# A change to a kernel

A Trainium2 kernel in raw Bass. Each change is traced through the code before it is run; then its result is given, and at the end why.

## The inputs

From the reference program:

~~~python
kernel_name = 'mk_lm_tower_d1_tok_ids256_r4_76e77f'
~~~

The reference program's inputs, by name, type and shape:

~~~text
x: int32 [32, 256]
L0_tok_emb: float32 [64, 128]
L0_tok_pos: float32 [8, 128]
L0_tok_lw1: float32 [128, 256]
L0_tok_lb1: float32 [256]
L0_tok_lw2: float32 [256, 128]
L0_tok_lb2: float32 [128]
L0_tok_lln_g: float32 [128]
L0_tok_lln_b: float32 [128]
L0_tok_pool_w: float32 [128, 128]
L0_tok_pool_b: float32 [128]
L0_tok_msg_w1: float32 [256, 128]
L0_tok_msg_b1: float32 [128]
L0_tok_msg_w2: float32 [128, 128]
L0_tok_msg_b2: float32 [128]
L0_tok_upd_w1: float32 [256, 128]
L0_tok_upd_b1: float32 [128]
L0_tok_upd_w2: float32 [128, 128]
L0_tok_upd_b2: float32 [128]
L0_tok_mln_g: float32 [128]
L0_tok_mln_b: float32 [128]
L0_tok_bc_w: float32 [128, 128]
L0_tok_bc_b: float32 [128]
L0_tok_fln_g: float32 [128]
L0_tok_fln_b: float32 [128]
L0_tok_head_w: float32 [128, 64]
L0_attn_w_qkv: float32 [64, 192]
L0_attn_w_proj: float32 [64, 64]
L0_attn_b_proj: float32 [64]
L0_attn_slopes: float32 [8]
L0_ffn_Wr: float32 [64, 8]
L0_ffn_W1s: float32 [64, 256]
L0_ffn_b1s: float32 [256]
L0_ffn_W2s: float32 [256, 64]
L0_ffn_b2s: float32 [64]
L0_ffn_W1p: float32 [8, 64, 256]
L0_ffn_b1p: float32 [8, 256]
L0_ffn_W2p: float32 [8, 256, 64]
L0_ffn_b2p: float32 [8, 64]
~~~

## The kernel

This version passes the check below. Parts that the changes do not touch are left out, as marked.

~~~python
from contextlib import ExitStack
import concourse.bass as bass
from concourse import mybir
from concourse.alu_op_type import AluOpType as ALU
ACT = mybir.ActivationFunctionType
F32 = mybir.dt.float32
F16 = mybir.dt.float16
BF16 = mybir.dt.bfloat16
I32 = mybir.dt.int32
AX_X = mybir.AxisListType.X
P = 128
VOCAB, POS, DT, ROUNDS, WIN = 64, 8, 128, 3, 4
NB, SEQ = 32, 256
CPB = SEQ // POS
NCHUNK = NB * CPB
HALF = NCHUNK // 2
HB = HALF // CPB
# ... lines 18 to 23 left out
WARM = 8
# ... lines 25 to 27 left out
NQ = NCHUNK // P
QT = P * POS
TAB = DT + D
TABP = TAB + DT
C_ID, C_CEN, C_DIFF, C_CAUS, C_II, C_BLK = 0, 128, 256, 384, 512, 576
C_THR, C_LOW, C_COL, C_INV, C_NEGC, C_END = 640, 648, 712, 720, 752, 880
# ... lines 34 to 38 left out
class Steps:
    def __init__(self, eng, sem):
        self.eng, self.sem, self.origin, self.k = eng, sem, 0, 0
    def step(self, ins):
        ins.then_inc(self.sem, 1)
        self.k += 1
    def settle(self):
        self.eng.wait_ge(self.sem, self.origin + self.k)
# ... lines 47 to 51 left out
        assert self.k == self.per, ("steps in the loop's body", self.k)
        self.origin, self.k = self.start + times * self.per, 0
def build(nc, ids, emb, pos, consts, towerw, towerb, updb2, attnw, bproj, slopes, w1, b1, w2, b2, out):
    mask_rows = nc.dram_tensor("mask_rows", [NQ, E * POS, P], F32).ap()
    out_v = out.rearrange("b (j c) d -> (b j) (c d)", c=POS)
    with ExitStack() as ctx:
        def sb(name, shape, dt=F32):
# ... lines 59 to 64 stand in the diff
        identh = sb("identh", [P, P], F16)
        pair_sum = sb("pair_sum", [P, D], F16)
        tw = sb("tw", [P, T_END])
        tb = sb("tb", [P, B_END])
        updb2_bc = sb("updb2_bc", [P, DT])
        bproj_bc = sb("bproj_bc", [P, D])
        slope_bc = sb("slope_bc", [P, H])
# ... lines 72 to 83 left out
        slab2 = sb("slab2", [P, POS * NCHUNK // 2])
        onehot = slab2[:, :].bitcast(BF16).rearrange("p (c n) -> p c n", c=POS)
        embt = sb("embt", [P, DT])
        postab = sb("postab", [P, 4, DT])
        htab = sb("htab", [P, 4, DT])
        table = sb("table", [P, POS, TABP], BF16)
        table3 = sb("table3", [P, POS, TABP], BF16)
        bcparts = sb("bcparts", [P, 3, NQ, TAB], BF16)
        rt = sb("rt", [P, TAB])
        bx = sb("bx", [P, TAB])
# ... lines 94 to 96 left out
        hT = sb("hT", [P, 2, HALF])
        slab = sb("slab", [P, 10240])
        w1_raw = slab[:, 10240 - NT1 * P:10240]
        pre = slab[:, 0:2 * (WIN + 1) * HALF].rearrange("p (f d n) -> p f d n", f=2, d=WIN + 1)
        slab3 = sb("slab3", [P, 12 * HALF])
        def part3(k, n, dt=F32):
            x = slab3[:, k * HALF:(k + n) * HALF]
            return x if dt is F32 else x.bitcast(dt)
        lnT, g1 = part3(0, 1), part3(1, 2).rearrange("p (f n) -> p f n", f=2)
        xt = part3(3, 1).rearrange("p (t n) -> p t n", t=4)
        locd = part3(4, 2).rearrange("p (c k v) -> p c k v", c=POS, k=2)
        locdb = part3(6, 2).rearrange("p (c k v) -> p c k v", c=POS, k=2)
        tab_top = sb("tab_top", [P, 2, TABP], BF16)
        tab_rest = slab[:, 6 * NCHUNK:6 * NCHUNK + 2 * TABP].rearrange("p (k n) -> p k n", k=2)
        a_sb = part3(8, 2).rearrange("p (f n) -> p f n", f=2)
        msum = part3(10, 2).rearrange("p (f n) -> p f n", f=2)
# ... lines 113 to 119 stand in the diff
        gring = slab[:, 0:GR * QT].rearrange("p (s n) -> p s n", s=GR)
        mb = slab[:, GR * QT:GR * QT + 4 * QT].rearrange("p (s n) -> p s n", s=4)
        h_res = sb("h_res", [P, NQ * POS * D])
        xs1 = sb("xs1", [P, QT], F16)
        xs2 = sb("xs2", [P, NQ * QT], F16)
        u_sb = part3(3, 1).rearrange("p (c n) -> p c n", c=POS)
# ... lines 126 to 129 left out
        q32 = slab[:, 4 * QT:5 * QT].bitcast(F16).rearrange("p (g n) -> p g n", g=2)
        k32 = slab[:, 5 * QT:6 * QT].bitcast(F16).rearrange("p (g n) -> p g n", g=2)
# ... lines 132 to 137 left out
        probs = slab[:, 0:4 * QT].rearrange("p (s j n) -> p s j n", s=2, j=4)
# ... lines 139 to 142 left out
        st = {n: sb(f"st_{n}", [P, POS, 6]) for n in ("t", "u", "f", "a", "c")}
        stx = {n: sb(f"stx_{n}", [P, 6, POS]) for n in ("t", "u", "f", "a", "c")}
        rstd = {n: sb(f"rstd_{n}", [P, POS]) for n in ("t", "u", "f", "a", "c")}
# ... lines 146 to 162 left out
        def s(name):
            if name not in SEMS:
                SEMS[name] = ctx.enter_context(nc.semaphore(name))
            return SEMS[name]
        block = ctx.enter_context(nc.Block())
        @block.sync
        def _(sp):
# ... lines 170 to 175 left out
            for k in range(4):
                if k >= 3:
                    sp.wait_ge(s("onehot_ready"), k - 2)
                sp.dma_start(ids_stage[:, k % 3, :],
                             ids[2 * k * NCHUNK:2 * (k + 1) * NCHUNK].partition_broadcast(P)
# ... lines 181 to 188 left out
            with sp.Fori(0, NQ) as q:
                sp.wait_ge(s("mT_ready"), q + 1)
                sp.dma_start(mask_rows[bass.ds(q, 1)].rearrange("q r p -> (q r) p"), mT[:, :]
                             ).then_inc(s("m_stored"), 16)
            def load_masks(q, free):
                sp.wait_ge(s("m_stored"), q * 16 + 16)
                for pr in range(E // 2):
                    if free is not None:
                        sp.wait_ge(s("m_used"), free + pr)
                    for k in range(2):
                        e = 2 * pr + k
                        sp.dma_start(
                            mb[64 * k:64 * k + 64, pr:pr + 1, :],
                            mask_rows[bass.ds(q, 1), e * POS:(e + 1) * POS, :].rearrange("q r p -> q (r p)")
# ... lines 203 to 209 left out
        def _(pe):
            def mm(o, lhsT, rhs, start=True, stop=True):
                return nc.tensor.matmul(o, lhsT, rhs, start=start, stop=stop, skip_group_check=True)
# ... lines 213 to 232 left out
            mm(PS[:, 4, 128:128 + D], tw[:, T_BCT:T_BCT + P], rt[:, DT:TAB]).then_inc(s("bx_mm"), 1)
            pe.wait_ge(s("locb_ready"), 1)
            pe.wait_ge(s("bx_ready"), 1)
            for c in range(POS + 2):
                bank = 5 + c % 3
                if c < POS:
                    if c >= 3:
                        pe.wait_ge(s("tab_mid"), c - 2)
                    mm(PS[:, bank, 0:TAB], locdb[:, c, :, :], rt[:, :])
                    mm(PS[:, bank, TAB:TABP], locd[:, c, :, :], tw[:, T_PW:T_PW + P]).then_inc(s("tab_mm"), 1)
                if c >= 2:
                    b = c - 2
                    if b % 2 == 0:
                        pe.wait_ge(s("onehot_ready"), b // 2 + 1)
                    pe.wait_ge(s("tab_ready"), b + 1)
                    for f in range(2):
                        oh = onehot[:, b, f * HALF:(f + 1) * HALF]
                        mm(PS[:, 4 * f, :], table[:, b, TAB:TABP], oh, start=b == 0, stop=False)
# ... lines 251 to 256 stand in the diff
                mm(PS[:, 4 * f, :], tw[:, T_MA:T_MA + P], hT[:, f, :]).then_inc(s(f"t_ab{f}"), 1)
            def keep_warm(bank, n):
                for _ in range(n):
                    mm(PS[:, bank, :], identb[:, :], onehot[:, 0, 0:HALF])
            t_first(0, 1)
            pe.wait_ge(s("top_ready"), 1)
            pe.wait_ge(s("ld_rows"), 32)
            for w in range(2 * ROUNDS + 1):
                x, y, rx, ry = w % 2, (w + 1) % 2, w // 2, (w - 1) // 2
                if w >= 1:
                    pe.wait_ge(s(f"t_gu{y}"), ry + 1)
# ... lines 268 to 270 left out
                    i.then_inc(s(f"t_r{y}"), 1)
                if w < 2 * ROUNDS:
                    if w == 1:
                        pe.wait_ge(s("h_ready1"), 1)
                    mm(PS[:, 4 * x + 3, :], tw[:, T_UA:T_UA + P], hT[:, x, :], start=True, stop=False)
                    pe.wait_ge(s(f"t_a{x}"), rx + 1)
                    mm(PS[:, 4 * x, :], top_row[:, :],
# ... lines 278 to 285 stand in the diff
                    i.then_inc(s(f"t_T{y}"), 1)
                if w + 1 < 2 * ROUNDS:
                    t_first(y, (w + 1) // 2 + 1)
# ... lines 289 to 317 stand in the diff
                for c in range(POS):
                    i = nc.tensor.transpose(psT16[:, c * P:(c + 1) * P], xhl[:, c, :], identh[:, :])
                i.then_inc(s("a_T"), 1)
            def c_transposes(q):
                pe.wait_ge(s("c_lo"), q + 1)
                pe.wait_ge(s("c_hi"), q + 1)
# ... lines 324 to 326 left out
            def c_router(q):
                pe.wait_ge(s("xs2_ready"), q + 1)
                for c in range(POS):
                    x = xs2[:, bass.ds(q * QT + c * P, P)]
# ... lines 331 to 337 left out
            def b_queries_keys(q, uses):
                for u in uses:
# ... lines 340 to 342 left out
                    elif not isinstance(q, int) or q > 0:
# ... lines 344 to 348 left out
            def b_values(q):
                pe.wait_ge(s("a_ucopy"), q * 4 + 8 if not isinstance(q, int) else min(q * 4 + 8, 4 * NQ))
                for n in range(8):
                    o = PS[:, BANK_Q, n * D:(n + 1) * D]
# ... lines 353 to 356 left out
                for b in range(4):
                    o = PS[:, BANK_A, b * D:(b + 1) * D]
# ... lines 359 to 366 left out
            def b_state(q):
                pe.wait_ge(s("ktok_ready"), q + 1)
                pe.wait_ge(s("vdec_ready"), q + 1)
                for b in range(4):
                    i = mm(PS[0:D, BANK_A, 256 + b * D:256 + (b + 1) * D], ktok[:, b, :], vdec[:, b, :])
                i.then_inc(s("kv_mm"), 1)
            def b_scores(q, n):
                b = n // 2
                for j in (2 * (n % 2), 2 * (n % 2) + 1):
                    if not isinstance(q, int) or 16 * q + 4 * b + j - 3 > 0:
# ... lines 377 to 407 left out
            def quad(q, has_n, has_a, has_c):
                pe.wait_ge(s("qk_split"), q * 8 + 8)
                for n in range(8):
# ... lines 411 to 418 left out
                    if n == 1 and has_a:
                        a_rows(q + 2, 0, ("sbd_ready", q + 1))
                        a_rows(q + 2, 1, ("vdec_ready", q + 1))
# ... lines 422 to 429 left out
                    if n in (3, 4) and has_a:
                        a_rows(q + 2, n - 1, None)
# ... lines 432 to 439 left out
                    b_values(q + 1)
                if has_c:
                    pe.wait_ge(s("r_log"), q)
                    c_mask_transpose(q - 1)
                b_project(q)
                if has_n:
# ... lines 446 to 458 stand in the diff
            b_queries_keys(0, range(8))
            b_values(0)
            b_chunk_queries(0)
            quad(0, True, True, False)
            with pe.Fori(1, NQ - 2) as q:
                quad(q, True, True, True)
# ... lines 465 to 467 left out
            def l1(q, t):
                if not isinstance(q, int) or q > 0 or t >= 2:
                    pe.wait_ge(s("gelu_done"), q * NT1 + t - 1)
                for w, first in ((w1_hi, True), (w1_lo, False)):
                    for half in range(2):
                        i = mm(PS[:, 2 * (t % 2) + half, :], w[:, t, :],
                               xs2[:, bass.ds(q * QT + half * 512, 512)], start=first, stop=not first)
                i.then_inc(s("l1_done"), 1)
            def l2(q, u):
# ... lines 477 to 479 left out
                banks = BANK_Q - 2 * (unit % 2)
                if first:
                    need = {0: 0, 1: -1, 2: 1, 3: 2, 4: 3}[unit]
                    if not isinstance(q, int) or 5 * q + need > 0:
                        pe.wait_ge(s("y_used"), q * 5 + need)
                    if unit == 2 and (not isinstance(q, int) or q > 0):
# ... lines 486 to 492 left out
            def fold(q):
                pe.wait_ge(s("ylo_ready"), q + 1)
                for c in range(POS):
                    o = PS[:, BANK_Q, c * D:(c + 1) * D]
# ... lines 497 to 499 left out
            def ffn(q, has_fold, has_next):
                for u in range(NT1 // 2):
# ... lines 502 to 504 left out
                    elif has_next:
# ... lines 506 to 543 left out
        def _(act):
            def a(o, i, f=ACT.Identity, **kw):
                return nc.scalar.activation(o, i, f, **kw)
            act.dma_start(cst[:, :], consts).then_inc(s("ld_cst"), 16)
            act.dma_start(slope_bc[:, :], slopes.partition_broadcast(P)).then_inc(s("ld_slope"), 16)
            act.dma_start(slope_col[:, :], bass.AP(tensor=slopes.tensor, offset=slopes.offset,
# ... lines 550 to 557 left out
            a(kdec[:, :], slope_row[:, :, :], ACT.Exp, scale=cst[:, C_COL + 4:C_COL + 5]).then_inc(s("kdec_ready"), 1)
# ... lines 559 to 566 left out
            a(locd[:, :, :, :], PS[:, 3, :].rearrange("p (c o v) -> p c o v", o=1, v=VOCAB)
              .broadcast_to([P, POS, 2, VOCAB]), bias=tb[:, B_L2:B_L2 + 1]).then_inc(s("loc_ready"), 1)
            act.wait_ge(s("ghc"), 1)
            a(rt[:, DT:TAB], PS[:, 4, 0:D]).then_inc(s("rt_ready"), 1)
# ... lines 571 to 574 left out
            a(bx[:, DT:TAB], PS[:, 4, 128:128 + D]).then_inc(s("bx_ready"), 1)
            for c in range(POS):
                act.wait_ge(s("tab_mm"), c + 1)
                if c >= 2:
                    act.wait_ge(s("tab_mid"), c - 1)
                a(tab_top[:, c % 2, :], PS[:, 5 + c % 3, 0:TABP], ACT.Copy).then_inc(s("tab_hi"), 1)
            for f in range(2):
# ... lines 582 to 590 stand in the diff
                if w >= 1:
                    act.wait_ge(s(f"t_u{y}"), ry + 1)
                    a(gu_sb[:, y, :], PS[:, 4 * y + 3, :], ACT.Gelu, bias=updb1_all[:, :]).then_inc(s(f"t_gu{y}"), 1)
                if w < 2 * ROUNDS:
                    for d in range(WIN + 1):
# ... lines 596 to 616 stand in the diff
                    act.wait_ge(s("a_T"), q)
                a(xhl[:, :, 0:D], xn[:, :, :], ACT.Copy).then_inc(s("a_hi"), 1)
            def a_evacuate(q):
                act.wait_ge(s("a_T"), q + 1)
                if not isinstance(q, int) or q > 0:
                    act.wait_ge(s("qc_mm"), q)
                    act.wait_ge(s("ktok_mm"), q)
                a(xs1[:, :].rearrange("p (n c) -> p c n", c=POS), psT16.rearrange("p (c n) -> p c n", c=POS),
                  ACT.Copy).then_inc(s("xs1_ready"), 1)
            def c_high(q):
                act.wait_ge(s("c_xn"), q + 1)
                if not isinstance(q, int) or q > 0:
                    act.wait_ge(s("c_T"), q)
                a(xhl2[:, :, 0:D], xn2[:, :, :], ACT.Copy).then_inc(s("c_hi"), 1)
            def c_evacuate(q):
                act.wait_ge(s("c_T"), q + 1)
                a(xs2[:, bass.ds(q * QT, QT)], psT16, ACT.Copy).then_inc(s("xs2_ready"), 1)
# ... lines 634 to 636 left out
            def c_mask_copy(q):
                act.wait_ge(s("m_T"), q + 1)
                if not isinstance(q, int) or q > 0:
                    act.wait_ge(s("m_stored"), q * 16)
                a(mT[:, :], PS[0:D, BANK_T, 0:P], ACT.Copy).then_inc(s("mT_ready"), 1)
            def b_high(q, uses):
                for u in uses:
                    act.wait_ge(s("qk_mm"), q * 8 + u + 1)
                    if not isinstance(q, int) or q > 0 or u >= 4:
                        act.wait_ge(s("qk_split"), q * 8 + u - 3)
                    a(qk_hi[:, u % 4, :], PS[:, u % 4, :], ACT.Copy).then_inc(s("qk_hi_ready"), 1)
            def b_value_copies(q):
                act.wait_ge(s("v_mm"), q + 1)
                if not isinstance(q, int) or q > 0:
                    act.wait_ge(s("pv_done"), q * 4)
                pv = PS[:, BANK_Q, :].rearrange("p (n g j d) -> p n g j d", n=8, g=2, j=4)
                for g in range(2):
                    a(vx[:, :, g, :].rearrange("p n (j w) -> p n j w", w=40)[:, :, :, 0:DH], pv[:, :, g, :, :],
                      ACT.Copy).then_inc(s("vx_ready"), 1)
                act.wait_ge(s("ktok_mm"), q + 1)
                a(ktok[:, :, :], PS[:, BANK_A, 0:4 * D].rearrange("p (b n) -> p b n", b=4), ACT.Copy
                  ).then_inc(s("ktok_ready"), 1)
            def b_output_high(q):
                act.wait_ge(s("pv_done"), q * 4 + 4)
                if not isinstance(q, int) or q > 0:
                    act.wait_ge(s("proj_mm"), q)
                for k in range(2):
                    a(ostk[0:D, :].rearrange("p (b a n) -> p b a n", b=4, a=2)[:, :, k, :],
                      PS[64 * k:64 * k + 64, BANK_O, :].rearrange("p (b n) -> p b n", b=4), ACT.Copy
                      ).then_inc(s("ohi_ready"), 1)
            def quad(q, has_n, has_a, has_c):
                for n in range(8):
# ... lines 669 to 674 left out
                    if n == 2 and has_a:
                        a_copies(q + 2, (0,))
                    if n == 3 and has_a:
                        a_copies(q + 2, (1,))
                    if n == 3 and has_c:
                        c_evacuate(q - 1)
                    if n in (4, 5) and has_a:
                        a_copies(q + 2, (n - 2,))
                    if n == 5 and has_c:
                        c_exp(q - 1)
                if has_n:
                    b_high(q + 1, (0, 1, 2, 3))
                b_output_high(q)
                if has_n:
                    b_high(q + 1, (4, 5, 6, 7))
                if has_c:
# ... lines 691 to 697 stand in the diff
            b_high(0, range(8))
            b_value_copies(0)
            quad(0, True, True, False)
            with act.Fori(1, NQ - 2) as q:
                quad(q, True, True, True)
            quad(NQ - 2, True, False, True)
            quad(NQ - 1, False, False, True)
            def y_high(q):
                act.wait_ge(s("y_acc"), q + 1)
                if not isinstance(q, int) or q > 0:
                    act.wait_ge(s("f_mm"), q)
                a(y_hi[:, :], yacc[:, :], ACT.Copy).then_inc(s("yhi_ready"), 1)
            def store(q):
                act.wait_ge(s("f_used"), q + 1)
                act.dma_start(out_v[bass.ds(q * P, P), :], obuf[:, :]).then_inc(s("out_done"), 16)
            def gelu(q, t):
                act.wait_ge(s("l1_done"), q * NT1 + t + 1)
                if not isinstance(q, int) or 9 * q + t // 2 - 2 > 0:
# ... lines 716 to 742 left out
        def _(dve):
            v = nc.vector
            ch = Steps(dve, s("dve_step"))
            tt = v.tensor_tensor
            def stats_tail(n, key, width):
                e, x = st[key], stx[key]
                ch.step(tt(x[:, 0, 0:n], e[:, 0:n, 1], e[:, 0:n, 4], ALU.subtract))
                ch.step(tt(x[:, 1, 0:n], e[:, 0:n, 2], e[:, 0:n, 5], ALU.add))
                ch.step(tt(x[:, 2, 0:n], e[:, 0:n, 1], e[:, 0:n, 4], ALU.add))
                ch.settle()
                ch.step(tt(x[:, 3, 0:n], x[:, 0, 0:n], x[:, 0, 0:n], ALU.mult))
                ch.step(v.tensor_scalar(x[:, 5, 0:n], x[:, 2, 0:n], 0.5, None, ALU.mult))
                ch.settle()
                ch.step(v.scalar_tensor_tensor(x[:, 0, 0:n], x[:, 3, 0:n], width / 4.0, x[:, 1, 0:n],
                                               ALU.mult, ALU.add))
                ch.settle()
                v.tensor_scalar(x[:, 4, 0:n], x[:, 0, 0:n], 1.0 / width, EPS, ALU.mult, ALU.add
                                ).then_inc(s("stats_" + key), 1)
            dve.wait_ge(s("ld_cst"), 16)
            v.tensor_copy(identb[:, :], ident).then_inc(s("identb_ready"), 1)
            v.tensor_copy(identh[:, :], ident).then_inc(s("identb_ready"), 1)
            dve.wait_ge(s("ld_slope"), 32)
            v.tensor_copy(slope_row[:, :, :], slope_bc[:, :].rearrange("p (h o) -> p h o", o=1)
                          .broadcast_to([P, H, DH])).then_inc(s("slope_ready"), 1)
            v.tensor_scalar(neg_slope[:, :], slope_bc[:, :], -1.0, None, ALU.mult).then_inc(s("slope_ready"), 1)
            v.tensor_copy(rt[:, 0:DT], ident).then_inc(s("rt_id"), 1)
            v.tensor_copy(pair_sum[:, :], cst[:, C_II:C_II + D]).then_inc(s("zero_ready"), 1)
            dve.wait_ge(s("ld_emb"), 64)
            for k in range(4):
                tt(htab[:, k, :], embt[:, :], postab[:, k, :], ALU.add).then_inc(s("htab_ready"), 1)
            dve.wait_ge(s("htab_ready"), 4)
            for k in range(4):
                ch.step(v.bn_stats(st["t"][:, k, :], htab[:, k, :]))
            ch.settle()
            stats_tail(4, "t", DT)
            dve.wait_ge(s("rstd_t"), 1)
            for k in range(4):
                v.tensor_scalar(xt[:, k, :], htab[:, k, :], stx["t"][:, 5, k:k + 1], rstd["t"][:, k:k + 1],
                                ALU.subtract, ALU.mult).then_inc(s("xt_ready"), 1)
            dve.wait_ge(s("ld_tow"), 32)
            ch.step(v.tensor_copy(fb_bc[:, :], tb[:, B_FB:B_FB + 1].broadcast_to([P, P])))
            ch.step(v.tensor_copy(bx[:, 0:DT], tw[:, T_BC:T_BC + DT]))
            ch.settle()
            v.tensor_scalar(gh[:, :], tw[:, T_HW:T_HW + D], tb[:, B_FG:B_FG + 1], None, ALU.mult
                            ).then_inc(s("gh_ready"), 1)
            for k in range(4):
# ... lines 789 to 793 left out
                v.tensor_scalar(onehot[:, 2 * k:2 * k + 2, :], ids_stage[:, k % 3, :],
                                cst[:, C_COL:C_COL + 1], None, ALU.is_equal).then_inc(s("onehot_ready"), 1)
            for c in range(POS):
                dve.wait_ge(s("tab_hi"), c + 1)
                top, acc = tab_top[:, c % 2, :], PS[:, 5 + c % 3, 0:TABP]
                ch.step(v.scalar_tensor_tensor(table[:, c, :], top, cst[:, C_COL + 3:C_COL + 4], acc,
                                               ALU.mult, ALU.add))
                if c >= 2:
                    dve.wait_ge(s("tab_ready"), c - 1)
                tt(tab_rest[:, c % 2, :], acc, top, ALU.subtract).then_inc(s("tab_mid"), 1)
            dve.wait_ge(s("decay_raw"), 8)
            tt(decay[:, :, :, :].rearrange("p j g c -> p (j g) c"), decay[:, :, :, :].rearrange("p j g c -> p (j g) c"),
               cst[:, C_CAUS:C_CAUS + CH].rearrange("p (o c) -> p o c", o=1).broadcast_to([P, H, CH]), ALU.mult
               ).then_inc(s("decay_ready"), 1)
            dve.wait_ge(s("dec_raw"), 1)
            v.tensor_scalar(dec[:, :], dec[:, :], DH ** -0.5 / SW ** 2, None, ALU.mult).then_inc(s("decay_ready"), 1)
            inv = cst[:, C_INV:C_INV + CPB].rearrange("p (o n) -> p o n", o=1).broadcast_to([P, HB, CPB])
            def seqs(x):
                return x.rearrange("p (b n) -> p b n", b=HB)
            for f in range(2):
                for d in range(1, WIN + 1):
                    ch.step(v.memset(seqs(pre[:, f, d, :])[:, :, 0:d], 0.0))
            def messages(f, r, lags):
                for d in lags:
                    if d == 0:
                        dve.wait_ge(s(f"t_a{f}"), r + 1)
                    tt(seqs(pre[:, f, d, :])[:, :, d:CPB], seqs(PS[:, 4 * f + 1, :])[:, :, 0:CPB - d],
                       seqs(a_sb[:, f, :])[:, :, d:CPB], ALU.add).then_inc(s(f"t_pre{f}"), 1)
            def message_sum(f, r):
                dve.wait_ge(s(f"t_g{f}"), 5 * r + 2)
                ch.step(tt(msum[:, f, :], pre[:, f, 0, :], pre[:, f, 1, :], ALU.add))
                for d in range(2, WIN + 1):
                    dve.wait_ge(s(f"t_g{f}"), 5 * r + d + 1)
                    ch.settle()
                    i = tt(msum[:, f, :], msum[:, f, :], pre[:, f, d, :], ALU.add)
# ... lines 829 to 876 stand in the diff
                    i.then_inc(s("a_stat"), 1)
                if pairs[-1] == 3:
                    dve.wait_ge(s("a_stat"), q * 4 + 4)
# ... lines 880 to 885 stand in the diff
                    ch.step(v.bn_stats(st["a"][:, c, :], h_res[:, bass.ds(q * POS * D + c * D, D)]))
                ch.settle()
                stats_tail(8, "a", D)
            def c_stats(q):
                if not isinstance(q, int) or q >= 0:
                    dve.wait_ge(s("h2_done"), q + 1)
                for c in (1, 2, 3, 4, 5, 6, 7, 0):
                    ch.step(v.bn_stats(st["c"][:, c, :], h_res[:, bass.ds(q * POS * D + c * D, D)]))
                ch.settle()
                stats_tail(8, "c", D)
            def c_logits(q):
                dve.wait_ge(s("r_mm"), q + 1)
                ps = PS[:, BANK_T, 0:POS * E].rearrange("p (c e) -> p c e", c=POS)
                ch.step(v.tensor_reduce(rmax[:, 0, :], ps, op=ALU.max, axis=AX_X))
                ch.settle()
                tt(rlog[:, :, :], ps, bc_d(rmax[:, 0, :], E), ALU.subtract).then_inc(s("r_log"), 1)
            def c_top2(q):
                dve.wait_ge(s("r_exp"), q + 1)
                ch.step(v.tensor_reduce(rmax[:, 1, :], rexp[:, :, :], op=ALU.add, axis=AX_X))
                ch.settle()
                ch.step(v.reciprocal(rmax[:, 2, :], rmax[:, 1, :]))
                ch.settle()
                ch.step(tt(rw[:, :, :], rexp[:, :, :], bc_d(rmax[:, 2, :], E), ALU.mult))
                ch.settle()
                wj = rw[:, :, :].rearrange("p c (o j) -> p c o j", o=1).broadcast_to([P, POS, E, E])
                we = rw[:, :, :].rearrange("p c (e o) -> p c e o", o=1).broadcast_to([P, POS, E, E])
                tt(rge[:, :, :, :], wj, we, ALU.is_ge).then_inc(s("r_ge"), 1)
            def c_top2_rest(q):
                dve.wait_ge(s("r_df"), q + 1)
                ch.step(v.tensor_reduce(rank[:, :, :], rdf[:, :, :, :], op=ALU.add, axis=AX_X))
                ch.settle()
                thr = cst[:, C_THR:C_THR + E].rearrange("p (o n) -> p o n", o=1).broadcast_to([P, POS, E])
                ch.step(tt(rank[:, :, :], rank[:, :, :], thr, ALU.is_lt))
                ch.settle()
                ch.step(tt(rw[:, :, :], rw[:, :, :], rank[:, :, :], ALU.mult))
                ch.settle()
                ch.step(v.tensor_reduce(rmax[:, 1, :], rw[:, :, :], op=ALU.add, axis=AX_X))
                ch.settle()
                ch.step(v.reciprocal(rmax[:, 3, :], rmax[:, 1, :]))
                ch.settle()
                if not isinstance(q, int) or q > 0:
                    dve.wait_ge(s("m_T"), q)
                tt(mtok[:, 0:POS * E].rearrange("p (e c) -> p c e", e=E), rw[:, :, :], bc_d(rmax[:, 3, :], E),
                   ALU.mult).then_inc(s("m_ready"), 1)
            def b_split(q, uses):
                for u in uses:
                    dst, g, half = (q32, k32)[u // 4], u // 2 % 2, u % 2
                    dve.wait_ge(s("qk_hi_ready"), q * 8 + u + 1)
                    if u == 0 and (not isinstance(q, int) or q > 0):
                        dve.wait_ge(s("scores"), q * 16)
                    v.scalar_tensor_tensor(
                        dst[:, g, half * 512:(half + 1) * 512], qk_hi[:, u % 4, :],
                        cst[:, C_COL + 1 + u // 4:C_COL + 2 + u // 4], PS[:, u % 4, :], ALU.mult, ALU.add
                    ).then_inc(s("qk_split"), 1)
            def b_decayed_values(q):
                dve.wait_ge(s("vx_ready"), q * 2 + 2)
                if not isinstance(q, int) or q > 0:
                    dve.wait_ge(s("kv_mm"), q)
                pv = PS[:, BANK_Q, :].rearrange("p (b a n) -> p b a n", b=4, a=2)[:, :, 0, :]
                tt(vdec[:, :, :], pv, kdec[:, :].rearrange("p (o n) -> p o n", o=1).broadcast_to([P, 4, D]),
                   ALU.mult).then_inc(s("vdec_ready"), 1)
            def b_decayed_queries(q):
                dve.wait_ge(s("qc_mm"), q + 1)
                if not isinstance(q, int) or q > 0:
                    dve.wait_ge(s("pv_done"), q * 4)
                tt(qdec[0:D, :, :], PS[0:D, BANK_T, :].rearrange("p (b n) -> p b n", b=4),
                   dec[:, :].rearrange("p (o n) -> p o n", o=1).broadcast_to([D, 4, CH]), ALU.mult
                   ).then_inc(s("qdec_ready"), 1)
            def b_masked_state(q):
                dve.wait_ge(s("kv_mm"), q + 1)
                tt(sbd[0:D, :, :], PS[0:D, BANK_A, 256:512].rearrange("p (b n) -> p b n", b=4),
                   cst[0:D, C_BLK:C_BLK + D].rearrange("p (o n) -> p o n", o=1).broadcast_to([D, 4, D]), ALU.mult
                   ).then_inc(s("sbd_ready"), 1)
            def b_mask(q, n):
                b = n // 2
                for j in (2 * (n % 2), 2 * (n % 2) + 1):
                    dve.wait_ge(s("scores"), q * 16 + 4 * b + j + 1)
                    if j == 0 and (not isinstance(q, int) or 4 * q + b - 1 > 0):
                        dve.wait_ge(s("pv_done"), q * 4 + b - 1)
                    tt(probs[:, b % 2, j, :].rearrange("p (a n) -> p a n", a=2),
                       PS[:, j, :].rearrange("p (a n) -> p a n", a=2),
                       decay[:, j, :, :].rearrange("p (o g) c -> p o (g c)", o=1).broadcast_to([P, 2, 2 * CH]),
                       ALU.mult).then_inc(s("mask_done"), 1)
            def b_output_low(q):
                for k in range(2):
# ... lines 971 to 973 left out
                    tt(lo, PS[64 * k:64 * k + 64, BANK_O, :].rearrange("p (b n) -> p b n", b=4), hi, ALU.subtract
                       ).then_inc(s("olo_ready"), 1)
            def b_residual(q):
                hq = h_res[:, bass.ds(q * POS * D, POS * D)]
                dve.wait_ge(s("proj_mm"), q + 1)
                dve.wait_ge(s("h_bias"), q + 1)
                v.scalar_tensor_tensor(hq, PS[:, BANK_O, :], SW ** -2, hq, ALU.mult, ALU.add
                                       ).then_inc(s("h2_done"), 1)
            def quad(q, has_n, has_a, has_c):
                for n in range(8):
# ... lines 984 to 988 left out
                    if n in (2, 3, 4, 5) and has_a:
                        a_stats(q + 2, (n - 2,))
# ... lines 991 to 998 left out
                if has_c:
                    c_top2_rest(q - 1)
                b_output_low(q)
                if has_n:
                    b_split(q + 1, (4, 5, 6, 7))
                    b_decayed_values(q + 1)
# ... lines 1005 to 1011 stand in the diff
            dve.wait_ge(s("decay_ready"), 2)
            b_split(0, range(8))
            b_decayed_values(0)
            b_decayed_queries(0)
            a_hidden_stats(1)
            quad(0, True, True, False)
# ... lines 1018 to 1027 left out
            def use_unit(q, unit):
                acc = PS[:, BANK_Q - 2 * (unit % 2):BANK_Q + 2 - 2 * (unit % 2), :]
                dve.wait_ge(s("l2_done"), q * 9 + 2 * unit + 1)
                y2 = yacc[:, :].rearrange("p (k n) -> p k n", k=2)
                if unit == 0:
                    if not isinstance(q, int) or q > 0:
# ... lines 1034 to 1038 left out
                v.scalar_tensor_tensor(ytmp[:, :].rearrange("p (k n) -> p k n", k=2), acc, b2_sb[:, unit:unit + 1],
                                       mb[:, pr, :].rearrange("p (k n) -> p k n", k=2), ALU.add, ALU.mult
                                       ).then_inc(s("y_used"), 1)
                dve.wait_ge(s("y_used"), q * 5 + unit + 1)
                tt(yacc[:, :], yacc[:, :], ytmp[:, :], ALU.add).then_inc(s("m_used"), 1)
                dve.wait_ge(s("m_used"), q * 4 + unit)
            def y_low(q):
                dve.wait_ge(s("yhi_ready"), q + 1)
                if not isinstance(q, int) or q > 0:
                    dve.wait_ge(s("f_mm"), q)
                tt(y_lo[:, :], yacc[:, :], y_hi[:, :], ALU.subtract).then_inc(s("ylo_ready"), 1)
            def finish(q):
                dve.wait_ge(s("f_mm"), q + 1)
                if not isinstance(q, int) or q > 0:
                    dve.wait_ge(s("out_done"), q * 16)
                tt(obuf[:, :], PS[:, BANK_Q, :], h_res[:, bass.ds(q * POS * D, POS * D)], ALU.add).then_inc(s("f_used"), 1)
# ... lines 1055 to 1070 left out
        def _(pool):
# ... lines 1072 to 1075 left out
            g.memset(table3[:, :, :], 0.0).then_inc(s("table3_zero"), 1)
            pool.wait_ge(s("table3_zero"), 1)
            def power(key, count, n=POS):
                pool.wait_ge(s("stats_" + key), count)
                g.tensor_tensor(rstd[key][:, 0:n], stx[key][:, 4, 0:n], minus_half[:, 0:n], ALU.pow
                                ).then_inc(s("rstd_" + key), 1)
            power("t", 1, 4)
            def split(raw, hi, lo, ready):
                chp.step(g.tensor_scalar(raw, raw, SW, 0.0, ALU.mult, ALU.add))
                chp.settle()
                chp.step(g.tensor_copy(hi, raw))
                chp.settle()
                g.tensor_tensor(lo, raw, hi, ALU.subtract).then_inc(s(ready), 1)
# ... lines 1089 to 1091 left out
            chp.step(g.memset(top_row[:, :], 0.0))
            chp.settle()
# ... lines 1094 to 1097 left out
            for c in range(POS):
                pool.wait_ge(s("tab_mid"), c + 1)
                g.tensor_tensor(table3[64:128, c, :], tab_rest[64:128, c % 2, :], table[64:128, c, :], ALU.subtract
# ... lines 1101 to 1107 left out
            for r in range(ROUNDS):
                power("t", r + 2, 4)
                power("u", r + 1, 4)
            def bc_d(x, width):
                return x.rearrange("p (c o) -> p c o", o=1).broadcast_to([P, POS, width])
            def bc_row(x):
                return x.rearrange("p (o n) -> p o n", o=1).broadcast_to([P, POS, D])
            def h_rows(q):
                return h_res[:, bass.ds(q * POS * D, POS * D)].rearrange("p (c n) -> p c n", c=POS)
            def a_hidden(q):
                power("f", q + 1)
                pool.wait_ge(s("rstd_f"), q + 1)
                pool.wait_ge(s("a_ucopy"), q * 4 + 4)
                g.tensor_tensor(xn[:, :, :], u_sb[:, :, :], bc_d(rstd["f"][:, :], D), ALU.mult
                                ).then_inc(s("a_u_used"), 1)
                pool.wait_ge(s("a_u_used"), q + 1)
                g.tensor_tensor(h_rows(q), xn[:, :, :], bc_row(hb[:, :]), ALU.add).then_inc(s("a_h"), 1)
            def normalize(q, key, x, x_hl):
                power(key, q + 1)
                chp.step(g.tensor_tensor(x[:, :, :], h_rows(q), bc_d(stx[key][:, 5, :], D), ALU.subtract))
                chp.settle()
                pool.wait_ge(s("rstd_" + key), q + 1)
                g.tensor_tensor(x[:, :, :], x[:, :, :], bc_d(rstd[key][:, :], D), ALU.mult
                                ).then_inc(s(key + "_xn"), 1)
                if key == "a":
                    g.tensor_tensor(h_rows(q), h_rows(q), bc_row(bproj_bc[:, :]), ALU.add).then_inc(s("h_bias"), 1)
                pool.wait_ge(s(key + "_xn"), q + 1)
                pool.wait_ge(s(key + "_hi"), q + 1)
                g.tensor_tensor(x_hl[:, :, D:2 * D], x[:, :, :], x_hl[:, :, 0:D], ALU.subtract
                                ).then_inc(s(key + "_lo"), 1)
            def c_ranks(q):
                low = cst[:, C_LOW:C_LOW + E * E].rearrange("p (o n) -> p o n", o=1).broadcast_to([P, POS, E * E])
                flat = rge[:, :, :, :].rearrange("p c e j -> p c (e j)")
                pool.wait_ge(s("r_ge"), q + 1)
                chp.step(g.tensor_tensor(flat, flat, low, ALU.mult))
                chp.settle()
                g.tensor_tensor(rdf[:, :, :, :], rge[:, :, :, :], rge[:, :, :, :].rearrange("p c e j -> p c j e"),
                                ALU.subtract).then_inc(s("r_df"), 1)
# ... lines 1146 to 1169 left out
def shape_constants():
# ... lines 1171 to 1173 left out
    c[:, C_CEN:C_CEN + P] = np.eye(P) - 1.0 / DT
# ... lines 1175 to 1192 left out
def laid_out(inputs):
# ... lines 1194 to 1217 left out
    arrays = {
        "ids": a["x"].reshape(NCHUNK, POS).T.reshape(-1),
# ... lines 1220 to 1246 left out
~~~

## The check

Each version is built for the chip and then run in the instruction-level simulator with its race detector on. The run must end, and the outputs must be finite and agree with the reference within bounds. A version can fail by a data race, a semaphore race, a deadlock, NaN or inf, wrong values, a read of memory that it has not written, or a refusal by the build. The simulator fills memory that was never written with NaN and refuses most reads of bytes that still belong to an earlier tile.

## Change 1, to the kernel above

~~~diff
--- before.py
+++ after.py
@@ -59,6 +59,8 @@
             return ctx.enter_context(nc.sbuf_tensor(name, shape, dt))
         PS = ctx.enter_context(nc.psum_tensor("PS", [P, 8, 512], F32))
         BANK_A, BANK_T, BANK_Q, BANK_O = 4, 5, 6, 7
+        def rows_bank(q, pair):
+            return (2, 3)[pair % 2] if isinstance(q, int) and q == 0 else (BANK_A, BANK_Q)[pair % 2]
         cst = sb("cst", [P, C_END])
         ident = cst[:, C_ID:C_ID + P]
         identb = sb("identb", [P, P], BF16)
@@ -113,7 +115,7 @@
         agg_sb = a_sb
         gu_sb = msum
         rtok = lnT.rearrange("p (t n) -> p t n", t=4), g1[:, 0, :].rearrange("p (t n) -> p t n", t=4)
-        bc_rest = slab[:, 0:NQ * TAB // 2]
+        bc_rest = slab[:, 6 * NCHUNK:6 * NCHUNK + NQ * TAB // 2]
         ids_stage = slab[:, 0:6 * NCHUNK].bitcast(I32).rearrange("p (k n) -> p k n", k=3)
         psT16 = PS[:, BANK_T, :].bitcast(F16)
         GR = 6
@@ -251,6 +253,28 @@
                         i = mm(PS[:, 4 * f, :], table3[:, b, TAB:TABP], oh, start=False, stop=b == POS - 1)
                         if b == POS - 1:
                             i.then_inc(s("summ"), 1)
+            def a_rows(q, pair, free):
+                bank = rows_bank(q, pair)
+                if pair >= 2:
+                    pe.wait_ge(s("a_ucopy"), q * 4 + pair - 1)
+                elif free is not None:
+                    pe.wait_ge(s(free[0]), free[1])
+                for c in (2 * pair, 2 * pair + 1):
+                    o = PS[:, bank, (c % 2) * TAB:(c % 2 + 1) * TAB]
+                    oh = onehot[:, c:c + 1, bass.ds(q * P, P)]
+                    for part in range(3):
+                        mm(o, identb[:, :], bcparts[:, part:part + 1, bass.ds(q, 1), :], start=part == 0, stop=False)
+                    mm(o, oh, table[:, c, 0:TAB], start=False, stop=False)
+                    i = mm(o, oh, table3[:, c, 0:TAB], start=False, stop=True)
+                i.then_inc(s("a_mm"), 1)
+            def chunk_adds(f):
+                pe.wait_ge(s(f"h_ready{f}"), ROUNDS + 1)
+                if f == 1:
+                    pe.wait_ge(s("bc_ready"), 1)
+                for k in range(4):
+                    o = PS[:, k // 2, (k % 2) * TAB:(k % 2 + 1) * TAB]
+                    i = mm(o, hT[:, f, k * P:(k + 1) * P], bx[:, :])
+                i.then_inc(s("bc_mm"), 1)
             def t_first(f, k):
                 pe.wait_ge(s(f"h_ready{f}"), k)
                 mm(PS[:, 4 * f + 1, :], tw[:, T_MB:T_MB + P], hT[:, f, :])
@@ -278,8 +302,14 @@
                        updb2_bc[:, :].rearrange("p (o n) -> p o n", o=1).broadcast_to([P, 4, DT]), start=True, stop=False)
                     for t in range(4):
                         mm(PS[:, 4 * x, t * P:(t + 1) * P], hT[:, x, t * P:(t + 1) * P], ident, start=False, stop=False)
+                if w == 2 * ROUNDS:
+                    pe.wait_ge(s("identb_ready"), 2)
+                    pe.wait_ge(s("bc_ready"), 1)
+                    a_rows(0, 0, None)
+                    a_rows(0, 1, None)
+                elif w >= 1:
+                    keep_warm(4 * y + 3, WARM)
                 if w >= 1:
-                    keep_warm(4 * y + 3, WARM)
                     pe.wait_ge(s(f"t_xc{y}"), 4 * ry + 4)
                     for t in range(4):
                         i = nc.tensor.transpose(PS[:, 4 * y + 1, t * P:(t + 1) * P], rtok[y][:, t, :], ident)
@@ -289,29 +319,11 @@
                 if w < 2 * ROUNDS:
                     pe.wait_ge(s(f"t_sum{x}"), rx + 1)
                     mm(PS[:, 4 * x + 2, :], tw[:, T_M2:T_M2 + P], msum[:, x, :]).then_inc(s(f"t_agg{x}"), 1)
+                    if w == 2 * ROUNDS - 1:
+                        chunk_adds(0)
                     pe.wait_ge(s(f"t_aggs{x}"), rx + 1)
                     mm(PS[:, 4 * x + 3, :], tw[:, T_UB:T_UB + P], agg_sb[:, x, :], start=False, stop=True
                        ).then_inc(s(f"t_u{x}"), 1)
-            for f in range(2):
-                pe.wait_ge(s(f"h_ready{f}"), ROUNDS + 1)
-                for q in range(4 * f, 4 * f + 4):
-                    o = PS[:, q // 2, (q % 2) * TAB:(q % 2 + 1) * TAB]
-                    i = mm(o, hT[:, q // 4, (q % 4) * P:(q % 4 + 1) * P], bx[:, :])
-                i.then_inc(s("bc_mm"), 1)
-            def a_rows(q, pair, free):
-                bank = BANK_A if pair % 2 == 0 else BANK_Q
-                if pair >= 2:
-                    pe.wait_ge(s("a_ucopy"), q * 4 + pair - 1)
-                elif free is not None:
-                    pe.wait_ge(s(free[0]), free[1])
-                for c in (2 * pair, 2 * pair + 1):
-                    o = PS[:, bank, (c % 2) * TAB:(c % 2 + 1) * TAB]
-                    oh = onehot[:, c:c + 1, bass.ds(q * P, P)]
-                    for part in range(3):
-                        mm(o, identb[:, :], bcparts[:, part:part + 1, bass.ds(q, 1), :], start=part == 0, stop=False)
-                    mm(o, oh, table[:, c, 0:TAB], start=False, stop=False)
-                    i = mm(o, oh, table3[:, c, 0:TAB], start=False, stop=True)
-                i.then_inc(s("a_mm"), 1)
             def a_transposes(q):
                 pe.wait_ge(s("a_lo"), q + 1)
                 pe.wait_ge(s("a_hi"), q + 1)
@@ -446,13 +458,13 @@
                     if has_c:
                         pe.wait_ge(s("mT_ready"), q)
                     b_chunk_queries(q + 1)
-            pe.wait_ge(s("identb_ready"), 2)
-            pe.wait_ge(s("bc_ready"), 1)
+            a_rows(0, 2, None)
+            a_rows(0, 3, None)
+            chunk_adds(1)
             for pair in range(4):
-                a_rows(0, pair, None)
-            for pair in range(4):
-                a_rows(1, pair, ("a_ucopy", 3 + pair))
+                a_rows(1, pair, None)
             a_transposes(0)
+            pe.wait_ge(s("bc_ready"), 2)
             pe.wait_ge(s("wa_ready"), 1)
             pe.wait_ge(s("zero_ready"), 5)
             pe.wait_ge(s("xs1_ready"), 1)
@@ -582,9 +594,22 @@
                 act.wait_ge(s("summ"), f + 1)
                 a(hT[:, f, :], PS[:, 4 * f, :], bias=tb[:, B_PB:B_PB + 1], scale=1.0 / POS
                   ).then_inc(s(f"h_ready{f}"), 1)
+            def a_copies(q, pairs):
+                for c2 in pairs:
+                    act.wait_ge(s("a_stat"), q * 4 + c2 + 1)
+                    if c2 == 0 and (not isinstance(q, int) or q > 0):
+                        act.wait_ge(s("a_u_used"), q)
+                    src = PS[:, rows_bank(q, c2), 0:2 * TAB].rearrange("p (c n) -> p c n", c=2)[:, :, DT:TAB]
+                    a(u_sb[:, 2 * c2:2 * c2 + 2, :], src, ACT.Copy).then_inc(s("a_ucopy"), 1)
+            def chunk_high(f):
+                act.wait_ge(s("bc_mm"), f + 1)
+                a(bcparts[:, 0, 4 * f:4 * f + 4, :].rearrange("p (k a) n -> p k (a n)", k=2),
+                  PS[:, 0:2, 0:2 * TAB], ACT.Copy).then_inc(s("bc_hi"), 1)
             act.wait_ge(s("updb1_ready"), 1)
             for w in range(2 * ROUNDS + 1):
                 x, y, rx, ry = w % 2, (w + 1) % 2, w // 2, (w - 1) // 2
+                if w == 2 * ROUNDS:
+                    chunk_high(0)
                 if w < 2 * ROUNDS:
                     act.wait_ge(s(f"t_ab{x}"), rx + 1)
                     a(a_sb[:, x, :], PS[:, 4 * x, :], bias=tb[:, B_M1:B_M1 + 1]).then_inc(s(f"t_a{x}"), 1)
@@ -596,21 +621,12 @@
                         act.wait_ge(s(f"t_pre{x}"), 5 * rx + d + 1)
                         v = pre[:, x, d, :].rearrange("p (b n) -> p b n", b=HB)[:, :, d:CPB]
                         a(v, v, ACT.Gelu).then_inc(s(f"t_g{x}"), 1)
+                if w == 2 * ROUNDS:
+                    a_copies(0, (0, 1))
                 if w >= 1:
                     act.wait_ge(s(f"t_T{y}"), ry + 1)
                     a(hT[:, y, :], PS[:, 4 * y + 1, :], bias=tb[:, B_MB:B_MB + 1], scale=tb[:, B_MG:B_MG + 1]
                       ).then_inc(s(f"h_ready{y}"), 1)
-            for f in range(2):
-                act.wait_ge(s("bc_mm"), f + 1)
-                a(bcparts[:, 0, 4 * f:4 * f + 4, :].rearrange("p (k a) n -> p k (a n)", k=2),
-                  PS[:, 2 * f:2 * f + 2, 0:2 * TAB], ACT.Copy).then_inc(s("bc_hi"), 1)
-            def a_copies(q, pairs):
-                for c2 in pairs:
-                    act.wait_ge(s("a_stat"), q * 4 + c2 + 1)
-                    if c2 == 0 and (not isinstance(q, int) or q > 0):
-                        act.wait_ge(s("a_u_used"), q)
-                    src = PS[:, BANK_A if c2 % 2 == 0 else BANK_Q, 0:2 * TAB].rearrange("p (c n) -> p c n", c=2)[:, :, DT:TAB]
-                    a(u_sb[:, 2 * c2:2 * c2 + 2, :], src, ACT.Copy).then_inc(s("a_ucopy"), 1)
             def a_high(q):
                 act.wait_ge(s("a_xn"), q + 1)
                 if not isinstance(q, int) or q > 0:
@@ -691,7 +707,8 @@
                     c_mask_copy(q - 1)
                 if has_n:
                     b_value_copies(q + 1)
-            a_copies(0, (0, 1, 2, 3))
+            a_copies(0, (2, 3))
+            chunk_high(1)
             a_copies(1, (0, 1, 2, 3))
             a_high(0)
             a_evacuate(0)
@@ -829,48 +846,11 @@
                     if d < WIN:
                         ch.step(i)
                 i.then_inc(s(f"t_sum{f}"), 1)
-            for w in range(2 * ROUNDS + 1):
-                x, y, rx, ry = w % 2, (w + 1) % 2, w // 2, (w - 1) // 2
-                key = "tu"[y]
-                if w >= 1:
-                    dve.wait_ge(s(f"t_agg{y}"), ry + 1)
-                    tt(seqs(agg_sb[:, y, :]), seqs(PS[:, 4 * y + 2, :]), inv, ALU.mult).then_inc(s(f"t_aggs{y}"), 1)
-                if w < 2 * ROUNDS:
-                    messages(x, rx, (0, 1))
-                if w >= 1:
-                    dve.wait_ge(s(f"t_r{y}"), ry + 1)
-                    for t in range(4):
-                        ch.step(v.bn_stats(st[key][:, t, :], PS[:, 4 * y, t * P:(t + 1) * P]))
-                    ch.settle()
-                    stats_tail(4, key, DT)
-                if w < 2 * ROUNDS:
-                    messages(x, rx, (2, 3, 4))
-                if w >= 1:
-                    dve.wait_ge(s("rstd_" + key), ry + 1 + (y == 0))
-                    for t in range(4):
-                        v.tensor_scalar(rtok[y][:, t, :], PS[:, 4 * y, t * P:(t + 1) * P], stx[key][:, 5, t:t + 1],
-                                        rstd[key][:, t:t + 1], ALU.subtract, ALU.mult).then_inc(s(f"t_xc{y}"), 1)
-                if w < 2 * ROUNDS:
-                    message_sum(x, rx)
-            rest = bc_rest.rearrange("p (k n) -> p k n", k=2)
-            def bc_split(f):
-                dve.wait_ge(s("bc_hi"), f + 1)
-                parts = [bcparts[:, k, 4 * f:4 * f + 4, :].rearrange("p (k a) n -> p k (a n)", k=2) for k in range(3)]
-                ch.step(tt(rest, PS[:, 2 * f:2 * f + 2, 0:2 * TAB], parts[0], ALU.subtract))
-                ch.settle()
-                ch.step(v.tensor_copy(parts[1], rest))
-                ch.settle()
-                tt(parts[2], rest, parts[1], ALU.subtract).then_inc(s("bc_ready"), 1)
-                dve.wait_ge(s("bc_ready"), f + 1)
-            bc_split(0)
-            dve.wait_ge(s("kdec_ready"), 1)
-            def bc_d(x, width):
-                return x.rearrange("p (c o) -> p c o", o=1).broadcast_to([P, POS, width])
             def a_stats(q, pairs):
                 for c2 in pairs:
                     dve.wait_ge(s("a_mm"), q * 4 + c2 + 1)
                     for c in (2 * c2, 2 * c2 + 1):
-                        bank = BANK_A if c2 % 2 == 0 else BANK_Q
+                        bank = rows_bank(q, c2)
                         i = v.bn_stats(st["f"][:, c, :], PS[:, bank, (c % 2) * TAB:(c % 2) * TAB + DT])
                         if c % 2 == 0:
                             ch.step(i)
@@ -880,6 +860,46 @@
                     if not isinstance(q, int) or q > 0:
                         dve.wait_ge(s("rstd_f"), q)
                     stats_tail(8, "f", DT)
+            rest = bc_rest.rearrange("p (k n) -> p k n", k=2)
+            def bc_split(f):
+                dve.wait_ge(s("bc_hi"), f + 1)
+                parts = [bcparts[:, k, 4 * f:4 * f + 4, :].rearrange("p (k a) n -> p k (a n)", k=2) for k in range(3)]
+                ch.step(tt(rest, PS[:, 0:2, 0:2 * TAB], parts[0], ALU.subtract))
+                ch.settle()
+                ch.step(v.tensor_copy(parts[1], rest))
+                ch.settle()
+                tt(parts[2], rest, parts[1], ALU.subtract).then_inc(s("bc_ready"), 1)
+                dve.wait_ge(s("bc_ready"), f + 1)
+            for w in range(2 * ROUNDS + 1):
+                x, y, rx, ry = w % 2, (w + 1) % 2, w // 2, (w - 1) // 2
+                key = "tu"[y]
+                if w >= 1:
+                    dve.wait_ge(s(f"t_agg{y}"), ry + 1)
+                    tt(seqs(agg_sb[:, y, :]), seqs(PS[:, 4 * y + 2, :]), inv, ALU.mult).then_inc(s(f"t_aggs{y}"), 1)
+                if w < 2 * ROUNDS:
+                    messages(x, rx, (0, 1))
+                else:
+                    bc_split(0)
+                if w >= 1:
+                    dve.wait_ge(s(f"t_r{y}"), ry + 1)
+                    for t in range(4):
+                        ch.step(v.bn_stats(st[key][:, t, :], PS[:, 4 * y, t * P:(t + 1) * P]))
+                    ch.settle()
+                    stats_tail(4, key, DT)
+                if w < 2 * ROUNDS:
+                    messages(x, rx, (2, 3, 4))
+                else:
+                    a_stats(0, (0, 1))
+                if w >= 1:
+                    dve.wait_ge(s("rstd_" + key), ry + 1 + (y == 0))
+                    for t in range(4):
+                        v.tensor_scalar(rtok[y][:, t, :], PS[:, 4 * y, t * P:(t + 1) * P], stx[key][:, 5, t:t + 1],
+                                        rstd[key][:, t:t + 1], ALU.subtract, ALU.mult).then_inc(s(f"t_xc{y}"), 1)
+                if w < 2 * ROUNDS:
+                    message_sum(x, rx)
+            dve.wait_ge(s("kdec_ready"), 1)
+            def bc_d(x, width):
+                return x.rearrange("p (c o) -> p c o", o=1).broadcast_to([P, POS, width])
             def a_hidden_stats(q):
                 dve.wait_ge(s("a_h"), q + 1)
                 for c in (1, 2, 3, 4, 5, 6, 7, 0):
@@ -1005,7 +1025,7 @@
                 b_residual(q)
                 if has_n:
                     b_decayed_queries(q + 1)
-            a_stats(0, (0, 1, 2, 3))
+            a_stats(0, (2, 3))
             bc_split(1)
             a_hidden_stats(0)
             a_stats(1, (0, 1, 2, 3))
~~~

### Trace

1. Hunks in order, with D = 64, TAB = 192, TABP = 320, NCHUNK = 1024, HALF = 512, NQ = 8.
 - `rows_bank`: banks 2/3 for the integer q = 0, otherwise BANK_A/BANK_Q (4/6).
 - `bc_rest`: slab columns 0:768 become 6144:6912.
 - PE definitions: `a_rows` moves up; `chunk_adds(f)` is new and uses banks 0 and 1 for both halves, with `h_ready{f}`, `bc_ready`, `bc_mm`.
 - PE tower: at w = 6 `a_rows(0,0)` and `a_rows(0,1)` replace `keep_warm`; at w = 5 `chunk_adds(0)` is added; the block after the loop goes.
 - PE prelude: `a_rows(0,2..3)`, `chunk_adds(1)`, `a_rows(1,*)` without `free`, then a wait for `bc_ready` 2.
 - ACT: `chunk_high(0)` and `a_copies(0,(0,1))` at w = 6; `chunk_high(1)` in the prelude.
 - DVE: `bc_split(0)` and `a_stats(0,(0,1))` at w = 6; the prelude keeps `(2,3)`; `bc_split` reads banks 0:2.

2. `bc_rest` has 8*192/2 = 768 fp32 columns, viewed as k = 2, n = 384, matching `PS[:, 0:2, 0:2 * TAB]`. Who else has 6144:6912? `tab_rest` is 6144:6784, written by DVE and read by Pool while building table3. Could DVE overwrite it before Pool's read ends? PE waits `tab_ready` b+1 for every b before the `summ` matmuls, and the tower follows from `summ` through hT. The Pool line holding that increment is cut, but the operation that writes table3 must be ordered before PE's table3 read. `pre` is 0:5120, probs/q32/k32 are 0:6144. `mb` starts at 6144, but its load waits for `m_stored`, which follows the router of the quads, long after `bc_split(1)`. `w1_raw` ends at 10240 and starts at 10240 − NT1*128; nine `l2` pairs give NT1 = 18, so 7936. No live overlap among printed views.

3. `chunk_adds(0)` at w = 5 (x = 1, y = 0) waits `h_ready0` >= 4. The increments are the initial one and ACT at w = 1, 3, 5. Can the fourth occur? ACT's w = 5 write waits `t_T0` >= 3, and PE issues that transpose earlier in w = 5. ACT's preceding Gelus need `t_pre1` from DVE at w = 5, which needs `t_r0`, also issued earlier by PE. So there is no cycle.

4. Are banks 0 and 1 free there? Bank 0 holds the f = 0 residual; DVE's last read is the rtok scaling, and PE waited `t_xc0` >= 4*2+4 = 12. Bank 1 holds the transposes; ACT's read is what increments `h_ready0`. `t_first(y, ...)` runs only if w+1 < 6, so nothing re-enters bank 1 at w = 5. Two groups share each bank: columns 0:192 and 192:384, each a single start matmul. The Trainium skill says a `first_mm` clears bits, not data, so the first result survives. This closes.

5. At w = 6 (x = 0, y = 1), does each engine move?
 - PE, end of w = 5, waits `t_aggs1` 3; DVE gives it as its first work at w = 6, before `bc_split(0)`, from `t_agg1` 3, issued before `chunk_adds(0)`.
 - PE then issues `t_u1`. ACT first does `chunk_high(0)` on `bc_mm` 1 (available), giving `bc_hi` 1, then the Gelu giving `t_gu1` 3.
 - DVE `bc_split(0)` gets `bc_hi` 1, settles between dependent operations and gives `bc_ready` 1.
 - PE gets `t_gu1`, issues `t_r1`, waits `bc_ready` 1, and runs `a_rows(0,0)` and `a_rows(0,1)`: `a_mm` 1, 2.
 - DVE does the u statistics, then `a_stats(0,(0,1))`: `a_stat` 1, 2, then rtok: `t_xc1` 12.
 - PE then transposes; ACT does its two copies and then hT[1].
 Every wait points backward. PE passes neither `a_mm` nor `t_xc1` before its prerequisites.

6. Banks 2 and 3 for `a_rows(0,0/1)`, with `free` None: bank 2 was last read by DVE for agg at w = 5; PE waited its `t_aggs0` 3 at the end of w = 4. Bank 3 was last read by ACT's Gelu at w = 5; PE waited `t_gu0` 3 there. `keep_warm` into bank 3 is PE's own work. The operands: bcparts part 0 is written by ACT before `bc_hi`, part 1 is settled, part 2 carries `bc_ready`. Parts for q = 0 lie in 0:4. The tables were waited through `tab_ready`, onehot through `onehot_ready`.

7. `u_sb` is slab3 slot 3, shared with `xt`. At w = 6 ACT writes columns of it while the tower still runs. Live tower buffers are slots 0 and 1 (rtok), 8–9 (a_sb), 10–11 (msum). `xt` was consumed before the local tables existed, upstream of the whole tower. No live overlap.

8. After the loop, `a_rows(0,2)` waits `a_ucopy` 1 and `a_rows(0,3)` waits 2. Each copy waited `a_stat`, so both DVE and ACT have left bank 2 or 3. ACT supplies these before hT[1], with no dependence on PE's later code.
 `chunk_adds(1)` waits `h_ready1` 4 (initial, w = 2, 4, 6) and `bc_ready` 1. The latter means DVE has finished reading banks 0 and 1, and ACT's read precedes it through `bc_hi`.

9. `a_rows(1,0)` and `a_rows(1,1)` lost their `a_ucopy` waits. Their banks are 4 and 6. Bank 4's last tower read is DVE's rtok, covered by `t_xc1` 12; bank 6's is agg, covered by `t_aggs1` 3. q = 0 no longer used 4 and 6, so the dropped waits guarded nothing here. Pairs 2 and 3 wait `a_ucopy` 5 and 6. q = 1 uses bcparts index 1, inside the first split.
 Bank 5 for `a_transposes(0)`: ACT's hT[1] read is behind `h_ready1` 4.

10. Prelude deadlock test. DVE: `a_stats(0,(2,3))` on `a_mm` 3, 4, then the tail waits `a_stat` 4, then `bc_split(1)` on `bc_hi` 2. ACT: copies on `a_stat` 3, 4, then `chunk_high(1)` on `bc_mm` 2, which PE issues without further ACT work. Pool's `a_hidden(0)` needs `rstd_f` 1 and `a_ucopy` 4, giving `a_h` and `a_u_used`. DVE passes `a_hidden_stats(0)`, then `a_stats(1)`; ACT copies q = 1, PE gets 5 and 6. Then `a_high(0)` feeds the transposes. It completes.

11. Banks 0–3 pass to the query/key matmuls. `bc_ready` 2 ends both reads of banks 0 and 1; `a_ucopy` 5, waited in `a_rows(1,2)`, ends those of 2 and 3. Are q = 4..7 of bcparts safe? Their `a_rows` come in the quads after `bc_ready` 2. `chunk_high(1)` writes indices 4:8 while PE reads 0 and 1: disjoint.

12. Symbolic q: in the Fori, `isinstance(q, int)` is false, so `rows_bank` yields 4 or 6; `quad(0)` passes q+2 = 2, also 4 or 6. DVE and ACT use the same function, so readers and writer agree. The `ch` steps moved within the code before the loops only shift counts that `settle` tracks; the loop bodies keep theirs. The definitions of `a_stats`, `bc_split`, `a_copies` and `chunk_high` precede their uses, and `bc_d` is not needed by them.

13. Weighing: no fault stands in the printed lines. Unprinted slab aliases and Pool staging leave a small doubt. The riskiest new access is PE's `chunk_adds(0)` into banks 0 and 1 inside the tower, closed by `pe.wait_ge(s(f"h_ready{f}"), ROUNDS + 1)` together with the earlier `t_xc0` wait. The expected outcome is a clean pass.

Verdict before the run: it passes the check (chance of passing: 87 in 100).

### Result

The version passed the check.

## Why change 1 passed

A near version deadlocked:

~~~text
DeadlockException: Deadlock detected!
simulate(): machine quiescent with 16 timeline(s) still parked — deadlock:
  The program has branches, so an instruction said to be still to come may never run.
  Core 0: ACT is stuck at I-2621 (Activ
~~~

From that version to this one:

~~~diff
--- before.py
+++ after.py
@@ -310,4 +310,5 @@
                 elif w >= 1:
                     keep_warm(4 * y + 3, WARM)
+                if w >= 1:
                     pe.wait_ge(s(f"t_xc{y}"), 4 * ry + 4)
                     for t in range(4):
~~~

The easiest place to break is PE's pass w = 6 = `2 * ROUNDS`, where x = 0, y = 1, ry = 2. The change turns the warm-up into a choice: `if w == 2 * ROUNDS:` runs two `a_rows`, and `elif w >= 1:` runs `keep_warm`. The wait on `t_xc{y}` and the transposes that increment `t_T{y}` must run after either arm. The second `if w >= 1:` ensures that.

The near version lacks that line, so by indentation the wait and transposes belong to the `elif`. They run at w = 1 to 5 and are skipped at w = 6. `t_T1` then gets increments only at w = 2 and 4 and stops at 2. ACT at w = 6 waits `act.wait_ge(s(f"t_T{y}"), ry + 1)`, which is 3. The message names ACT stuck at I-2621, cut at "(Activ"; that is likely the activation into `hT[:, 1, :]`. PE would then park in `chunk_adds(1)`, since `h_ready1` never reaches `ROUNDS + 1` = 4.

In the passing version DVE's scaling brings `t_xc1` to 12 without needing the third `t_T1` increment, so PE passes its wait and issues that increment. The deciding rule comes from the code: a wait is met only if increments reaching its value are issued. The message shows the park.

The trace in hindsight. The forecast was right. Step 5 decided it: it followed w = 6 through `t_aggs1` 3, `bc_mm` 1, `bc_ready` 1 and `t_xc1` 12, and reached "PE then transposes", the very block the near version skips there. It did not single out the second `if w >= 1:`. 

Step 2 rested on the left-out Pool increment for `tab_ready` and on NT1 inferred as 18. Step 12 rested on the partly omitted loop bookkeeping of `Steps`. The simulator run, with its race detector, settles these doubts for the build tested; it settles nothing about the chip.

To carry over. When a warm-up call in an unrolled loop becomes an if/elif, check by indentation which following waits and increments each arm still executes, and recount every semaphore for the special trip.
